# A change to a kernel

A Trainium2 kernel in raw Bass. Each change is traced through the code before it is run; then its result is given, and at the end why.

## The inputs

The reference program's inputs, by name, type and shape:

~~~text
x: float32 [2, 1024, 256]
ctx_1024: float32 [2, 77, 256]
mask_1x1xSxS2_fk0: float32 [1, 1, 1024, 77]
L0_attn_W: float32 [256, 256]
L0_xattn_Wq: float32 [256, 256]
L0_xattn_bq: float32 [256]
L0_xattn_Wk: float32 [256, 256]
L0_xattn_bk: float32 [256]
L0_xattn_Wv: float32 [256, 256]
L0_xattn_bv: float32 [256]
L0_xattn_Wo: float32 [256, 256]
L0_xattn_bo: float32 [256]
L0_ffn_router_ln_scale: float32 [256]
L0_ffn_router_ln_bias: float32 [256]
L0_ffn_router_w: float32 [8, 256]
L0_ffn_router_b: float32 [8]
L0_ffn_expert_ln_scale: float32 [8, 256]
L0_ffn_expert_ln_bias: float32 [8, 256]
L0_ffn_w1: float32 [8, 1024, 256]
L0_ffn_b1: float32 [8, 1024]
L0_ffn_w2: float32 [8, 256, 1024]
L0_ffn_b2: float32 [8, 256]
L1_attn_qK: float32 [256, 256]
L1_attn_qV: float32 [256, 256]
L1_attn_kK: float32 [256, 256]
L1_attn_kV: float32 [256, 256]
L1_attn_vK: float32 [256, 256]
L1_attn_vV: float32 [256, 256]
L1_attn_pK: float32 [256, 256]
L1_attn_pV: float32 [256, 256]
L1_attn_fK: float32 [1024, 256]
L1_attn_fV: float32 [1024, 256]
L1_xattn_norm_w: float32 [256]
L1_xattn_norm_b: float32 [256]
L1_xattn_norm1_w: float32 [256]
L1_xattn_norm1_b: float32 [256]
L1_xattn_Wq: float32 [256, 256]
L1_xattn_bq: float32 [256]
L1_xattn_Wk: float32 [256, 256]
L1_xattn_bk: float32 [256]
L1_xattn_Wv: float32 [256, 256]
L1_xattn_bv: float32 [256]
L1_xattn_Wo: float32 [256, 256]
L1_xattn_bo: float32 [256]
L1_ffn_shared_gate: float32 [512, 256]
L1_ffn_shared_up: float32 [512, 256]
L1_ffn_shared_down: float32 [256, 512]
L1_ffn_gate_w: float32 [8, 256, 512]
L1_ffn_up_w: float32 [8, 256, 512]
L1_ffn_down_w: float32 [8, 512, 256]
L1_ffn_router_w: float32 [8, 256]
L1_ffn_routing_bias: float32 [8]
~~~

## The kernel

This version passes the check below. Parts that the changes do not touch are left out, as marked.

~~~python
import concourse.bass as bass
import numpy as np
from concourse import mybir
from contextlib import ExitStack
F32 = mybir.dt.float32
BF16 = mybir.dt.bfloat16
I32 = mybir.dt.int32
U32 = mybir.dt.uint32
ACT = mybir.ActivationFunctionType
ALU = mybir.AluOpType
AX = mybir.AxisListType
P = 128
B, S, D = 2, 1024, 256
T = B * S // P
TB = S // P
DC = D // P
G = 4
GT = G * P
NG = T // G
GB = TB // G
H, DH = 16, 16
HB = P // DH
S2 = 77
# ... lines 24 to 31 stand in the diff
        return i * self.per + n
def tiles(nc, cx):
    def sb(name, shape, dt=F32):
        return cx.enter_context(nc.sbuf_tensor(name, shape, dt))
    return sb
def ln_stats(dve, stats, mv, sem_var, src, n, eps):
    for j in range(n):
        dve.bn_stats(stats[:, j, :], src[:, j, :])
    dve.drain()
    for j in range(n):
        dve.bn_aggr(mv[:, j, :], stats[:, j, :])
    dve.drain()
    dve.tensor_scalar(mv[:, 0:n, 1], mv[:, 0:n, 1], eps, None, ALU.add).then_inc(sem_var, 1)
def window_attention(nc, X, ident, ps, a, spare, x_loaded, prefetch):
    KW = 2 * P
    PADDED = S + 2 * WIN
    with ExitStack() as cx:
        sb = tiles(nc, cx)
        xT = sb("a_xT", [P, DC, B * PADDED])
        xs = spare[:, 0:B * (TB + 1) * D].rearrange("p (b t d) -> p b t d", b=B, t=TB + 1)
        w = sb("a_w", [P, DC, D])
        band = sb("a_band", [P, KW])
        pad = sb("a_pad", [1, B * PADDED])
        ones = sb("a_ones", [1, P])
        xwT = sb("a_xwT", [P, DC, GT])
        probs = sb("a_probs", [P, 2, KW])
        probsT = sb("a_probsT", [P, 2, 2, P])
        nmax = sb("a_nmax", [P, G])
        total = sb("a_total", [P, G])
        inv = sb("a_inv", [P, G])
        ra = sb("a_ra", [P, G, D])
        y = sb("a_y", [P, G, D])
        stats = sb("a_stats", [P, G, 6])
        mv = sb("a_mv", [P, G, 2])
        rstd = sb("a_rstd", [P, G])
        half = sb("a_half", [P, G])
        def sig(name, per=1):
            return Signal(cx, nc, "a_" + name, per)
        loaded, masks, zeroed = sig("loaded"), sig("masks"), sig("zeroed")
        xw_done, xw_out = sig("xw_done"), sig("xw_out")
        scored, maxed, exped = sig("scored", G), sig("maxed", G), sig("exped", G)
        turned, turned_out = sig("turned", G), sig("turned_out", G)
        mixed, relued, inved = sig("mixed", G), sig("relued", G), sig("inved", G)
        var, rs = sig("var"), sig("rs")
        block = cx.enter_context(nc.Block())
        @block.sync
        def _(sp):
            sp.wait_ge(zeroed.sem, 2)
            for b in range(B):
                sp.dma_start(xT[:, :, b * PADDED + WIN:b * PADDED + WIN + S],
                             a["xT"][:, b * S:(b + 1) * S].rearrange("(k p) t -> p k t", p=P)).then_inc(loaded.sem, 16)
            sp.dma_start(w[:, :, :], a["L0_attn_W"].rearrange("(k p) n -> p k n", p=P)).then_inc(loaded.sem, 16)
            for b in range(B):
                sp.dma_start(xs[WIN:P, b, 0:TB, :], a["x"][b, :, :].rearrange("(t p) d -> p t d", p=P)[0:WIN]).then_inc(loaded.sem, 16)
                sp.dma_start(xs[0:WIN, b, 1:TB + 1, :], a["x"][b, :, :].rearrange("(t p) d -> p t d", p=P)[WIN:P]).then_inc(loaded.sem, 16)
            prefetch(sp)
        @block.gpsimd
        def _(pool):
            pool.memset(xT[:, :, :], 0.0).then_inc(zeroed.sem, 1)
            pool.drain()
            for b in range(B):
                pool.memset(xs[0:WIN, b, 0, :], 0.0)
                pool.drain()
                pool.memset(xs[WIN:P, b, TB, :], 0.0)
                pool.drain()
            pool.memset(half[:, :], -0.5).then_inc(zeroed.sem, 1)
            pool.drain()
            pool.memset(pad[:, :], NEG)
            pool.drain()
            pool.memset(band[:, :], 0.0)
            pool.drain()
            pool.memset(ones[:, :], 1.0)
            for b in range(B):
                pool.drain()
                pool.memset(pad[:, b * PADDED + WIN:b * PADDED + WIN + S], 0.0)
            pool.drain()
            pool.affine_select(out=band[:, :], in_=band[:, :], compare_op=ALU.is_ge, fill=NEG,
                               base=0, pattern=[[1, KW]], channel_multiplier=-1)
            pool.drain()
            pool.affine_select(out=band[:, :], in_=band[:, :], compare_op=ALU.is_ge, fill=NEG,
                               base=2 * WIN, pattern=[[-1, KW]], channel_multiplier=1).then_inc(masks.sem, 1)
            with pool.Fori(0, NG) as i:
                pool.wait_ge(var.sem, var.at(i, 1))
                pool.tensor_tensor(rstd[:, :], mv[:, :, 1], half[:, :], ALU.pow).then_inc(rs.sem, 1)
# ... lines 116 to 167 left out
        def _(act):
            with act.Fori(0, NG) as i:
                act.wait_ge(xw_done.sem, xw_done.at(i, 1))
                nc.scalar.activation(xwT[:, :, :], ps[:, 0:DC, :], ACT.Copy).then_inc(xw_out.sem, 1)
                for step in range(G + 2):
# ... lines 173 to 180 left out
                    if 0 <= j < G:
                        act.wait_ge(mixed.sem, mixed.at(i, j + 1))
                        act.wait_ge(inved.sem, inved.at(i, j + 1))
                        if j == 0:
                            act.wait_ge(rs.sem, rs.at(i, 0))
# ... lines 186 to 188 left out
        def _(dve):
            dve.wait_ge(x_loaded, 16)
            with dve.Fori(0, NG) as i:
# ... lines 192 to 210 left out
                ln_stats(nc.vector, stats, mv, var.sem, y, G, 1e-5)
                dve.wait_ge(rs.sem, rs.at(i, 1))
# ... lines 213 to 216 left out
def cross_attention(nc, X, ident, ps, a, spare, layer):
    first = layer == 0
# ... lines 219 to 221 left out
    with ExitStack() as cx:
        tag = f"x{layer}_"
        sb = tiles(nc, cx)
# ... lines 225 to 255 left out
        def sig(name, per=1):
            return Signal(cx, nc, tag + name, per)
        loaded, masks = sig("loaded"), sig("masks")
        ctx_in, kv_mm, kv_out = sig("ctx_in", 16), sig("kv_mm", 3 if first else 3), sig("kv_out", 3)
        NLN = 1 if first else 2
        var, rs = sig("var", NLN), sig("rs", NLN)
# ... lines 262 to 265 left out
        scored, scored_out, topped, exped, summed, normed = (sig(n, G) for n in ("scored", "scored_out", "topped", "exped", "summed", "normed"))
# ... lines 267 to 273 left out
        block = cx.enter_context(nc.Block())
# ... lines 275 to 303 left out
        def _(pool):
# ... lines 305 to 320 left out
            with pool.Fori(0, B) as b:
# ... lines 322 to 324 left out
                def power(var, rs, i, n):
                    pool.wait_ge(var.sem, var.at(i, n + 1))
                    pool.tensor_tensor(rstd[:, :], mv[:, :, 1], half[:, :], ALU.pow).then_inc(rs.sem, 1)
                def attend(i, h):
                    if not first:
                        power(qvar, qrs, i, 0)
                    for step in range(G + 1):
# ... lines 332 to 340 left out
                        if 0 <= j < G:
                            m = j % 2
                            pool.wait_ge(summed.sem, summed.at(i, j + 1))
                            pool.tensor_tensor(att[:, m], att[:, m], total[:, m, :].unsqueeze(2).broadcast_to((P, H, S2)), ALU.mult).then_inc(normed.sem, 1)
                def finish(i, h):
                    for n in range(NLN):
                        power(var, rs, i, n)
                halves(pool, b, attend, finish)
        @block.tensor
        def _(pe):
            pe.wait_ge(loaded.sem, 16 * NLOAD)
            pe.wait_ge(masks.sem, 1)
            with pe.Fori(0, B) as b:
# ... lines 354 to 370 left out
                def attend(i, h):
# ... lines 372 to 384 left out
                    for step in range(G + 1):
# ... lines 386 to 395 left out
                        if 0 <= j < G:
                            pe.wait_ge(normed.sem, normed.at(i, j + 1))
# ... lines 398 to 451 left out
        def _(dve):
# ... lines 453 to 458 left out
            with dve.Fori(0, B) as b:
# ... lines 460 to 483 left out
                def norm(var, rs, i, n, src, dst):
                    ln_stats(nc.vector, stats, mv, var.sem, src, G, 1e-5)
                    dve.wait_ge(rs.sem, rs.at(i, n + 1))
# ... lines 487 to 552 left out
                def finish(i, h):
# ... lines 554 to 557 left out
                    else:
                        og = o[:, h * G:(h + 1) * G, :]
                        norm(var, rs, i, 0, og, lambda j: xn[:, j, :])
# ... lines 561 to 570 left out
                    norm(var, rs, i, NLN - 1, y, lambda j: X[:, bass.ds(i * G + j, 1), :].rearrange("p a d -> p (a d)"))
                halves(dve, b, attend, finish)
def slot_projections(nc, X, ident, ps, a, scratch, v_all):
    N = D
    SETS = ("q", "k", "v")
    with ExitStack() as cx:
        sb = tiles(nc, cx)
# ... lines 578 to 590 left out
        NS = 3 * G
        def sig(name, per=1):
            return Signal(cx, nc, "d_" + name, per)
        loaded, consts, var, rs = sig("loaded"), sig("consts"), sig("var"), sig("rs")
        h_ready, h_turned, h_out = sig("h_ready"), sig("h_turned"), sig("h_out")
        scored, maxed, exped, normed = sig("scored", NS), sig("maxed", NS), sig("exped", NS), sig("normed", NS)
# ... lines 597 to 599 left out
        stored = {n: sig("stored_" + n, 16) for n in ("q", "k")}
        block = cx.enter_context(nc.Block())
        @block.sync
        def _(sp):
# ... lines 604 to 606 left out
            with sp.Fori(0, NG) as i:
                for n, name in enumerate(("q", "k")):
                    sp.wait_ge(lo_out.sem, lo_out.at(i, n + 1))
                    rows = scratch[name].rearrange("s c p t -> p (s c) t")
                    sp.dma_start(rows[:, :, bass.ds(i * GT, GT)], part[name][:, :, :, :].rearrange("p s c t -> p (s c) t")).then_inc(stored[name].sem, 16)
            for name in ("q", "k"):
                sp.wait_ge(stored[name].sem, 16 * NG)
        @block.gpsimd
        def _(pool):
            pool.memset(half[:, :], -0.5)
            pool.drain()
            with pool.Fori(0, NG) as i:
                pool.wait_ge(var.sem, var.at(i, 1))
                pool.tensor_tensor(rstd[:, :], mv[:, :, 1], half[:, :], ALU.pow).then_inc(rs.sem, 1)
        @block.tensor
        def _(pe):
            pe.wait_ge(loaded.sem, 16 * 6)
            with pe.Fori(0, NG) as i:
# ... lines 625 to 630 left out
                for step in range(NS + 2):
# ... lines 632 to 641 left out
                    if 0 <= n < NS:
                        pe.wait_ge(normed.sem, normed.at(i, n + 1))
# ... lines 644 to 668 left out
        def _(act):
            with act.Fori(0, NG) as i:
                for step in range(NS + 3):
# ... lines 672 to 679 left out
                    if n >= 0 and n % G == G - 1 and n // G < 2:
# ... lines 681 to 683 left out
                        act.wait_ge(stored[name].sem, stored[name].at(i, 0))
# ... lines 685 to 688 left out
        def _(dve):
            flat = X[:, :, :].rearrange("p t d -> p (t d)")
            with dve.Fori(0, NG) as i:
                nc.vector.tensor_copy(xg[:, :, :].rearrange("p g d -> p (g d)"), flat[:, bass.ds(i * (G * D), G * D)])
                dve.drain()
                ln_stats(nc.vector, stats, mv, var.sem, xg, G, 1e-5)
                dve.wait_ge(rs.sem, rs.at(i, 1))
# ... lines 696 to 700 left out
                for step in range(NS + 4):
# ... lines 702 to 713 left out
                    if 0 <= n < NS:
# ... lines 715 to 717 left out
                        nc.vector.tensor_scalar(probs[:, n % 2, :], probs[:, n % 2, :], inv[:, n % 2:n % 2 + 1], None, ALU.mult).then_inc(normed.sem, 1)
# ... lines 719 to 732 left out
def causal_attention(nc, ident, ps, scratch, v_all, o_all, spare):
# ... lines 734 to 741 left out
    with ExitStack() as cx:
        sb = tiles(nc, cx)
# ... lines 744 to 756 left out
        def sig(name, per=1):
            return Signal(cx, nc, "t_" + name, per)
# ... lines 759 to 763 left out
        block = cx.enter_context(nc.Block())
# ... lines 765 to 913 left out
def slot_layers(nc, X, ident, ps, a, o_all, spare):
    NP, NF = 256, 1024
    CP, CF = NP // P, NF // P
    with ExitStack() as cx:
        sb = tiles(nc, cx)
# ... lines 919 to 934 left out
        def sig(name, per=1):
            return Signal(cx, nc, "e_" + name, per)
        loaded, var, rs = sig("loaded"), sig("var", 2), sig("rs", 2)
# ... lines 938 to 940 left out
        turned, turned_out, slotted, added = sig("turned", 2 * G), sig("turned_out", 2 * G), sig("slotted", 2 * G), sig("added", 2 * G)
        block = cx.enter_context(nc.Block())
# ... lines 943 to 947 left out
        def _(pool):
            pool.memset(half[:, :], -0.5)
            pool.drain()
            with pool.Fori(0, NG) as i:
                for n in range(2):
                    pool.wait_ge(var.sem, var.at(i, n + 1))
                    pool.tensor_tensor(rstd[:, :], mv[:, :, 1], half[:, :], ALU.pow).then_inc(rs.sem, 1)
# ... lines 955 to 957 left out
        def _(pe):
            pe.wait_ge(loaded.sem, 16 * 4)
            with pe.Fori(0, NG) as i:
                for l, (ready, done, out, src, dst) in enumerate(((og_ready, o_turned, oT_out, og, oT), (h_ready, h_turned, hT_out, hz, hT))):
# ... lines 962 to 968 left out
                    for step in range(G + 2):
# ... lines 970 to 989 left out
                        if 0 <= j < G:
                            n = l * G + j
                            pe.wait_ge(turned_out.sem, turned_out.at(i, n + 1))
                            if j >= 2:
                                pe.wait_ge(added.sem, added.at(i, n - 1))
# ... lines 995 to 1019 left out
        def _(dve):
            flat = X[:, :, :].rearrange("p t d -> p (t d)")
            oflat = o_all[:, :, :].rearrange("p t d -> p (t d)")
            with dve.Fori(0, NG) as i:
                def norm(n, src, dst):
                    ln_stats(nc.vector, stats, mv, var.sem, src, G, 1e-5)
                    dve.wait_ge(rs.sem, rs.at(i, n + 1))
                    for j in range(G):
                        last = nc.vector.tensor_scalar(dst(j), src[:, j, :], mv[:, j, 0:1], rstd[:, j:j + 1], ALU.subtract, ALU.mult)
                    return last
                nc.vector.tensor_copy(og[:, :, :].rearrange("p g d -> p (g d)"), oflat[:, bass.ds(i * (G * D), G * D)]).then_inc(og_ready.sem, 1)
                nc.vector.tensor_copy(xg[:, :, :].rearrange("p g d -> p (g d)"), flat[:, bass.ds(i * (G * D), G * D)])
                for l, (done, out, dst) in enumerate(((o_turned, oT_out, oT), (h_turned, hT_out, hT))):
                    w = (NP, NF)[l]
                    rest, sums = ((xg, z), (y, y))[l]
                    dve.wait_ge(done.sem, done.at(i, 1))
                    nc.vector.tensor_scalar(dst[:, :, :], ps[:, 0:DC, :], D ** -0.5, None, ALU.mult).then_inc(out.sem, 1)
                    for step in range(G + 2):
                        j = step
                        if j < G:
                            n = l * G + j
                            dve.wait_ge(scored.sem, scored.at(i, n + 1))
                            nc.vector.tensor_reduce(nmax[:, l, j:j + 1], ps[:, pair(l, j):pair(l, j) + 1 + l, :].rearrange("p a n -> p (a n)")[:, 0:w], AX.X, ALU.max,
                                                    negate=True).then_inc(maxed.sem, 1)
                        j = step - 2
                        if 0 <= j < G:
                            n = l * G + j
                            dve.wait_ge(slotted.sem, slotted.at(i, n + 1))
                            nc.vector.reciprocal(inv[:, l, j:j + 1], total[:, l, j:j + 1])
                            dve.drain()
                            nc.vector.scalar_tensor_tensor(out=sums[:, j, :], in0=ps[:, 6 + j % 2, 0:D], scalar=inv[:, l, j:j + 1], in1=rest[:, j, :],
                                                           op0=ALU.mult, op1=ALU.add).then_inc(added.sem, 1)
                    dve.drain()
                    if l == 0:
                        norm(0, z, lambda j: hz[:, j, :]).then_inc(h_ready.sem, 1)
                        nc.vector.tensor_tensor(y[:, :, :], z[:, :, :], xg[:, :, :], ALU.add)
                    else:
                        norm(1, y, lambda j: X[:, bass.ds(i * G + j, 1), :].rearrange("p a d -> p (a d)"))
                dve.drain()
K2 = 2
E8 = 8
def route(nc, X, ident, ps, a, scratch, routing, layer):
    first = layer == 0
    tag = f"r{layer}_"
    lead = 0 if first else T
    NT = routing["tiles"]
    with ExitStack() as cx:
        sb = tiles(nc, cx)
        xn_all = sb(tag + "xn_all", [P, T, D]) if first else X
        xg = sb(tag + "xg", [P, G, D])
        rT = sb(tag + "rT", [P, DC, GT])
        norms = sb(tag + "norms", [P, 2, DC])
        rwT = sb(tag + "rwT", [P, DC, E8])
        rb = sb(tag + "rb", [1, E8])
        ones1 = sb(tag + "ones1", [1, P])
        half = sb(tag + "half", [P, G])
        stats, mv, rstd = sb(tag + "stats", [P, G, 6]), sb(tag + "mv", [P, G, 2]), sb(tag + "rstd", [P, G])
        eight = sb(tag + "eight", [P, E8])
        eight_i = sb(tag + "eight_i", [P, E8], I32)
        before = sb(tag + "before", [P, P])
        every = sb(tag + "every", [P, P])
        starts = sb(tag + "starts", [1, NT])
        starts_i = sb(tag + "starts_i", [1, NT], I32)
        zeros = sb(tag + "zeros", [P, D])
        lg = sb(tag + "lg", [P, G, E8])
        lmax, lsum = sb(tag + "lmax", [P, G]), sb(tag + "lsum", [P, G])
        top = sb(tag + "top", [P, G, E8])
        idx = sb(tag + "idx", [P, G, E8], U32)
        idxf = sb(tag + "idxf", [P, G, K2])
        wsum = sb(tag + "wsum", [P, G])
        chosen = sb(tag + "chosen", [P, K2, T, E8])
        both = sb(tag + "both", [P, T, E8])
        rank = sb(tag + "rank", [P, T, E8])
        prior = sb(tag + "prior", [P, T, E8])
        count = sb(tag + "count", [P, T, E8])
        offset = sb(tag + "offset", [P, E8])
        padded = sb(tag + "padded", [P, E8])
        padded_i = sb(tag + "padded_i", [P, E8], I32)
        ended = sb(tag + "ended", [1, E8])
        prod = sb(tag + "prod", [P, T, E8])
        place = sb(tag + "place", [P, T])
        passed = sb(tag + "passed", [1, NT, E8])
        tile_f = sb(tag + "tile_f", [1, NT])
        weights, places, tile_expert = routing["weights"], routing["places"], routing["tile_expert"]
        def sig(name, per=1):
            return Signal(cx, nc, tag + name, per)
        loaded, consts, var, rs = sig("loaded"), sig("consts"), sig("var"), sig("rs")
# ... lines 1107 to 1113 stand in the diff
        def _(sp):
            routing["load_rest"](sp)
            sp.dma_start(rwT[:, :, :], a[L + "router_w"].rearrange("(k p) e -> p k e", p=P)).then_inc(loaded.sem, 16)
            sp.dma_start(rb[:, :], a[L + ("router_b" if first else "routing_bias")].rearrange("(a n) -> a n", a=1)).then_inc(loaded.sem, 16)
            if first:
                sp.dma_start(norms[:, 0, :], a[L + "router_ln_scale"]).then_inc(loaded.sem, 16)
                sp.dma_start(norms[:, 1, :], a[L + "router_ln_bias"]).then_inc(loaded.sem, 16)
                sp.wait_ge(consts.sem, 1)
                for t in range(scratch["tiles"]):
                    sp.dma_start(scratch["rows"][t * P:(t + 1) * P, :], zeros[:, :]).then_inc(cleared.sem, 16)
            else:
                sp.dma_start(scratch["rows"][0:T * P, :].rearrange("(t p) d -> p t d", p=P), X[:, :, :]).then_inc(kept.sem, 16)
                sp.wait_ge(kept.sem, 16)
        @block.gpsimd
        def _(pool):
            pool.memset(half[:, :], -0.5)
            pool.drain()
            pool.memset(ones1[:, :], 1.0)
            pool.drain()
            pool.memset(every[:, :], 1.0)
            pool.drain()
            pool.memset(before[:, :], 1.0)
            pool.drain()
            pool.affine_select(out=before[:, :], in_=before[:, :], compare_op=ALU.is_ge, fill=0.0, base=-1, pattern=[[1, P]], channel_multiplier=-1)
            pool.drain()
            pool.iota(eight_i[:, :], pattern=[[1, E8]], base=0, channel_multiplier=0)
            pool.drain()
            pool.iota(starts_i[:, :], pattern=[[P, NT]], base=0, channel_multiplier=0)
            pool.drain()
            pool.memset(zeros[:, :], 0.0).then_inc(consts.sem, 1)
            if first:
                with pool.Fori(0, NG) as i:
                    pool.wait_ge(var.sem, var.at(i, 1))
                    pool.tensor_tensor(rstd[:, :], mv[:, :, 1], half[:, :], ALU.pow).then_inc(rs.sem, 1)
                pool.wait_ge(cleared.sem, 16 * scratch["tiles"])
                pool.wait_ge(x_kept.sem, NG)
            pool.wait_ge(placed.sem, 1)
            for t in range(T):
                for k in range(K2):
                    pool.indirect_dma_start(scratch["rows"], bass.IndirectOffsetOnAxis(ap=places[:, t, k:k + 1], axis=0),
                                            xn_all[:, t, :], None).then_inc(scattered.sem, 16)
            pool.wait_ge(scattered.sem, 16 * T * K2)
        @block.tensor
        def _(pe):
            pe.wait_ge(loaded.sem, 16 * (4 if first else 2))
            pe.wait_ge(consts.sem, 1)
            with pe.Fori(0, NG) as i:
                pe.wait_ge(x_ready.sem, x_ready.at(i, 1))
                for j in range(G):
                    for k in range(DC):
                        last = nc.tensor.transpose(ps[:, k, j * P:(j + 1) * P], xg[:, j, k * P:(k + 1) * P], ident[:, :])
                last.then_inc(x_turned.sem, 1)
                pe.wait_ge(r_out.sem, r_out.at(i, 1))
                pe.wait_ge(logits_out.sem, logits_out.at(i, 0))
                for j in range(G):
                    for k in range(DC):
                        nc.tensor.matmul(ps[:, 2, j * E8:(j + 1) * E8], rT[:, k, j * P:(j + 1) * P], rwT[:, k, :], start=(k == 0), stop=False)
                    last = nc.tensor.matmul(ps[:, 2, j * E8:(j + 1) * E8], ones1[:, :], rb[:, :], start=False, stop=True)
                last.then_inc(logits.sem, 1)
            pe.wait_ge(chosen_all.sem, 1)
            flat = both[:, :, :].rearrange("p t e -> p (t e)")
            nc.tensor.matmul(ps[:, 3, 0:T * E8], before[:, :], flat, start=True, stop=True)
            nc.tensor.matmul(ps[:, 4, 0:T * E8], every[:, :], flat, start=True, stop=True).then_inc(counted.sem, 1)
        @block.scalar
        def _(act):
            with act.Fori(0, NG) as i:
                if first:
                    act.wait_ge(x_ready.sem, x_ready.at(i, 1))
                    nc.scalar.activation(xn_all[:, :, :].rearrange("p t d -> p (t d)")[:, bass.ds(i * (G * D), G * D)], xg[:, :, :].rearrange("p g d -> p (g d)"), ACT.Copy).then_inc(x_kept.sem, 1)
                act.wait_ge(lexp_in.sem, lexp_in.at(i, 1))
                nc.scalar.activation(lg[:, :, :], lg[:, :, :], ACT.Exp, scale=1.0 if first else -1.0).then_inc(lexp_out.sem, 1)
        @block.vector
        def _(dve):
            flat = X[:, :, :].rearrange("p t d -> p (t d)")
            dve.wait_ge(consts.sem, 1)
            dve.wait_ge(loaded.sem, 16 * (4 if first else 2))
            nc.vector.tensor_copy(eight[:, :], eight_i[:, :])
            nc.vector.tensor_copy(starts[:, :], starts_i[:, :])
            dve.drain()
            with dve.Fori(0, NG) as i:
# ... lines 1194 to 1196 left out
                if first:
                    dve.drain()
                    ln_stats(nc.vector, stats, mv, var.sem, xg, G, 1e-6)
                    dve.wait_ge(rs.sem, rs.at(i, 1))
# ... lines 1201 to 1241 left out
                nc.vector.tensor_tensor(weights[:, bass.ds(i * G, G), :], top[:, :, 0:K2], wsum[:, :].unsqueeze(2).broadcast_to((P, G, K2)), ALU.mult)
# ... lines 1243 to 1248 left out
            nc.vector.tensor_copy(rank[:, :, :].rearrange("p t e -> p (t e)"), ps[:, 3, 0:T * E8])
            nc.vector.tensor_copy(count[:, :, :].rearrange("p t e -> p (t e)"), ps[:, 4, 0:T * E8])
            nc.vector.memset(prior[:, 0, :], 0.0)
            dve.drain()
            for t in range(1, T):
                nc.vector.tensor_tensor(prior[:, t, :], prior[:, t - 1, :], count[:, t - 1, :], ALU.add)
                dve.drain()
            nc.vector.tensor_tensor(padded[:, :], prior[:, T - 1, :], count[:, T - 1, :], ALU.add)
# ... lines 1257 to 1270 left out
            nc.vector.tensor_tensor(rank[:, :, :], rank[:, :, :], offset[:, :].unsqueeze(1).broadcast_to((P, T, E8)), ALU.add)
            dve.drain()
            for k in range(K2):
# ... lines 1274 to 1277 left out
                nc.vector.tensor_copy(places[:, :, k], place[:, :])
# ... lines 1279 to 1290 left out
def experts(nc, W, ident, ps, a, scratch, routing, layer):
    first = layer == 0
    tag = f"m{layer}_"
    NT = routing["tiles"]
# ... lines 1295 to 1299 left out
    with ExitStack() as cx:
        sb = tiles(nc, cx)
# ... lines 1302 to 1310 left out
        tile_expert = routing["tile_expert"]
        def sig(name, per=1):
            return Signal(cx, nc, tag + name, per)
        loaded = sig("loaded")
        fetched = [sig(f"fetched{m}", 16) for m in range(2)]
# ... lines 1316 to 1318 left out
        stored = [sig(f"stored{m}", 16) for m in range(2)]
        if not first:
            acted = activated
        block = cx.enter_context(nc.Block())
# ... lines 1323 to 1332 left out
        def _(sp):
# ... lines 1334 to 1338 left out
            with sp.Fori(0, NT // 2) as i:
                for m in range(2):
# ... lines 1341 to 1345 left out
                    sp.dma_start(rows[:, m, :], scratch["rows"][bass.ds(n * P, P), :]).then_inc(fetched[m].sem, 16)
        @block.tensor
        def _(pe):
            pe.wait_ge(routing["weights_in"], routing["weights_count"])
            def turn(n, m, fresh):
                pe.wait_ge(fetched[m].sem, n * 8 + 16 - m * 8)
# ... lines 1352 to 1384 left out
                    last = nc.tensor.matmul(ps[:, 1, 0:D], hidT[:, m, c * P:(c + 1) * P], W[:, bass.ds(e * WE + IN + c * D, D)],
                                            start=(c == 0), stop=(c == FC - 1))
                last.then_inc(expert_done.sem, 1)
            steps(pe, begin, step)
        @block.scalar
        def _(act):
            def activate(n, m):
                if first:
                    act.wait_ge(activated.sem, n + 1)
                    nc.scalar.activation(hid[:, m, :], hid[:, m, :], ACT.Gelu).then_inc(acted.sem, 1)
                else:
                    act.wait_ge(hidden.sem, n + 1)
                    nc.scalar.activation(gate[:, m, :], ps[:, 2 + 2 * m, :], ACT.Silu).then_inc(acted_gate.sem, 1)
            def step(n, m, more):
                act.wait_ge(hid_turned.sem, n + 1)
                nc.scalar.activation(hidT[:, m, :], ps[:, 6:6 + FC // 4, :].rearrange("p a n -> p (a n)"), ACT.Copy).then_inc(hidT_out.sem, 1)
                if more or m == 0:
                    activate(n + 1, 1 - m)
                act.wait_ge(out_ready.sem, n + 1)
                act.dma_start(scratch["results"][bass.ds(n * P, P), :], out[:, m, :]).then_inc(stored[m].sem, 16)
            steps(act, lambda: activate(0, 0), step)
            for m in range(2):
                act.wait_ge(stored[m].sem, 16 * (NT // 2))
        @block.vector
        def _(dve):
            if first:
                dve.wait_ge(loaded.sem, 64)
            def take(n, m):
                e = expert_of(dve, n) if first else None
                dve.wait_ge(turned.sem, n + 1)
                dve.wait_ge(hidden.sem, n - 1) if not isinstance(n, int) or n >= 2 else None
                if first:
                    for k in range(DC):
                        last = nc.vector.tensor_scalar(rowsT[:, m, k, :], ps[:, 0, k * P:(k + 1) * P],
                                                       scale[:, :, :].rearrange("p e k -> p (e k)")[:, bass.ds(e * DC + k, 1)],
                                                       shift[:, :, :].rearrange("p e k -> p (e k)")[:, bass.ds(e * DC + k, 1)], ALU.mult, ALU.add)
                else:
                    last = nc.vector.tensor_copy(rowsT[:, m, :, :].rearrange("p k q -> p (k q)"), ps[:, 0, 0:D])
                last.then_inc(rowsT_out.sem, 1)
            def activate(n, m):
                if first:
                    e = expert_of(dve, n)
                    dve.wait_ge(hidden.sem, n + 1)
                    if not isinstance(n, int) or n >= 2:
                        dve.wait_ge(hid_turned.sem, n - 1)
                    nc.vector.tensor_tensor(hid[:, m, :], ps[:, 2 + 2 * m:4 + 2 * m, :].rearrange("p a n -> p (a n)"),
                                            b1[:, :, :].rearrange("p e f -> p (e f)")[:, bass.ds(e * F, F)], ALU.add).then_inc(activated.sem, 1)
                else:
                    dve.wait_ge(acted_gate.sem, n + 1)
                    if not isinstance(n, int) or n >= 2:
                        dve.wait_ge(hid_turned.sem, n - 1)
                    nc.vector.tensor_tensor(hid[:, m, :], ps[:, 3 + 2 * m, :], gate[:, m, :], ALU.mult).then_inc(activated.sem, 1)
            def begin():
                take(0, 0)
                activate(0, 0)
                take(1, 1)
            def step(n, m, more):
                if more or m == 0:
                    activate(n + 1, 1 - m)
                if more:
                    take(n + 2, m)
                e = expert_of(dve, n) if first else None
                dve.wait_ge(expert_done.sem, n + 1)
                dve.wait_ge(stored[m].sem, (n - m) * 8)
                if first:
                    nc.vector.tensor_tensor(out[:, m, :], ps[:, 1, 0:D], b2[:, :, :].rearrange("p e f -> p (e f)")[:, bass.ds(e * D, D)], ALU.add).then_inc(out_ready.sem, 1)
                else:
                    nc.vector.tensor_copy(out[:, m, :], ps[:, 1, 0:D]).then_inc(out_ready.sem, 1)
            steps(dve, begin, step)
def combine(nc, X, scratch, routing, layer, result=None, prefetch=None):
    first = layer == 0
    tag = f"c{layer}_"
    NBUF = 4
    with ExitStack() as cx:
        sb = tiles(nc, cx)
        got = sb(tag + "got", [P, NBUF, K2, D])
        common = None if first else sb(tag + "common", [P, T, D])
        y = sb(tag + "y", [P, T, D])
        half = sb(tag + "half", [P, G])
        stats, mv, rstd = sb(tag + "stats", [P, G, 6]), sb(tag + "mv", [P, G, 2]), sb(tag + "rstd", [P, G])
# ... lines 1465 to 1472 stand in the diff
            if prefetch is not None:
                prefetch(sp)
            if not first:
                sp.dma_start(common[:, :, :], scratch["results"][0:T * P, :].rearrange("(t p) d -> p t d", p=P)).then_inc(shared.sem, 16)
            if result is not None:
                for g in range(NG):
                    sp.wait_ge(normed.sem, g + 1)
                    sp.dma_start(result.rearrange("b (t p) d -> p (b t) d", p=P)[:, g * G:(g + 1) * G, :], X[:, g * G:(g + 1) * G, :]).then_inc(stored.sem, 16)
                sp.wait_ge(stored.sem, 16 * NG)
        @block.gpsimd
        def _(pool):
            pool.memset(half[:, :], -0.5)
            pool.drain()
            def power(g):
                pool.wait_ge(var.sem, g + 1)
                pool.tensor_tensor(rstd[:, :], mv[:, :, 1], half[:, :], ALU.pow).then_inc(rs.sem, 1)
            for t in range(T):
                if t >= NBUF:
                    pool.wait_ge(added.sem, t - NBUF + 1)
                for k in range(K2):
                    pool.indirect_dma_start(got[:, t % NBUF, k, :], None, scratch["results"][0:routing["tiles"] * P, :],
                                            bass.IndirectOffsetOnAxis(ap=places[:, t, k:k + 1], axis=0)).then_inc(fetched[t % NBUF].sem, 16)
                if t % G == G - 1 and t >= G:
                    power(t // G - 1)
            power(NG - 1)
        @block.vector
        def _(dve):
            if not first:
                dve.wait_ge(shared.sem, 16)
                nc.vector.tensor_tensor(X[:, :, :], X[:, :, :], common[:, :, :], ALU.add)
                dve.drain()
            for g in range(NG):
                for j in range(G):
                    t = g * G + j
                    dve.wait_ge(fetched[t % NBUF].sem, 32 * (t // NBUF + 1))
                    nc.vector.scalar_tensor_tensor(out=y[:, t, :], in0=got[:, t % NBUF, 0, :], scalar=weights[:, t, 0:1], in1=X[:, t, :], op0=ALU.mult, op1=ALU.add)
                    dve.drain()
                    nc.vector.scalar_tensor_tensor(out=y[:, t, :], in0=got[:, t % NBUF, 1, :], scalar=weights[:, t, 1:2], in1=y[:, t, :], op0=ALU.mult, op1=ALU.add).then_inc(added.sem, 1)
                dve.drain()
                ln_stats(nc.vector, stats, mv, var.sem, y[:, g * G:(g + 1) * G, :], G, 1e-5)
                dve.wait_ge(rs.sem, g + 1)
                for j in range(G):
                    t = g * G + j
                    last = nc.vector.tensor_scalar(X[:, t, :], y[:, t, :], mv[:, j, 0:1], rstd[:, j:j + 1], ALU.subtract, ALU.mult)
                last.then_inc(normed.sem, 1)
                dve.drain()
def decoder(nc, a, out):
    with ExitStack() as cx:
        X = cx.enter_context(nc.sbuf_tensor("X", [P, T, D], F32))
        ident = cx.enter_context(nc.sbuf_tensor("ident", [P, P], F32))
        ps = cx.enter_context(nc.psum_tensor("ps", [P, 8, 512], F32))
        EARLY, WORDS = 24 * 1024, 32 * 1024
        W = cx.enter_context(nc.sbuf_tensor("experts_w", [P, WORDS], F32))
        spare = W[:, EARLY:WORDS]
        weights = cx.enter_context(nc.sbuf_tensor("weights", [P, T, K2], F32))
        places = cx.enter_context(nc.sbuf_tensor("places", [P, T, K2], U32))
        tile_expert = cx.enter_context(nc.sbuf_tensor("tile_expert", [1, 64], I32))
        QT = T * K2 + E8
        scratch = {
            "tiles": T + QT,
            "rows": nc.dram_tensor("queue_rows", ((T + QT) * P, D), F32).ap(),
            "results": nc.dram_tensor("queue_results", ((T + QT) * P, D), F32).ap(),
            "q": nc.dram_tensor("q_parts", (3, DC, P, B * S), BF16).ap(),
            "k": nc.dram_tensor("k_parts", (3, DC, P, B * S), BF16).ap(),
            "max": nc.dram_tensor("max_parts", (3, 4 * S), BF16).ap(),
# ... lines 1538 to 1543 stand in the diff
            whole = EARLY // words
# ... lines 1545 to 1551 stand in the diff
        route0, route1 = routing(0), routing(1)
        with nc.Block() as block:
            @block.sync
            def _(sp):
                sp.dma_start(X[:, :, :], a["x"].rearrange("b (t p) d -> p (b t) d", p=P)).then_inc(x_loaded, 16)
            @block.gpsimd
            def _(pool):
                pool.memset(ident[:, :], 0.0)
                pool.drain()
                pool.affine_select(out=ident[:, :], in_=ident[:, :], compare_op=ALU.not_equal, fill=1.0,
                                   base=0, pattern=[[-1, P]], channel_multiplier=1)
        window_attention(nc, X, ident, ps, a, spare, x_loaded, route0["load_early"])
        nc.all_engine_barrier()
        cross_attention(nc, X, ident, ps, a, spare, 0)
        nc.all_engine_barrier()
        route(nc, X, ident, ps, a, scratch, route0, 0)
        nc.all_engine_barrier()
        experts(nc, W, ident, ps, a, scratch, route0, 0)
        nc.all_engine_barrier()
        combine(nc, X, scratch, route0, 0, prefetch=route1["load_early"])
        nc.all_engine_barrier()
        with nc.sbuf_tensor("v_all", [P, T, D], F32) as v_all:
            slot_projections(nc, X, ident, ps, a, scratch, v_all)
            nc.all_engine_barrier()
            causal_attention(nc, ident, ps, scratch, v_all, v_all, spare)
            nc.all_engine_barrier()
            slot_layers(nc, X, ident, ps, a, v_all, spare)
            nc.all_engine_barrier()
        cross_attention(nc, X, ident, ps, a, spare, 1)
        nc.all_engine_barrier()
        route(nc, X, ident, ps, a, scratch, route1, 1)
        nc.all_engine_barrier()
        experts(nc, W, ident, ps, a, scratch, route1, 1)
        nc.all_engine_barrier()
        combine(nc, X, scratch, route1, 1, result=out)
        nc.all_engine_barrier()
def features(v):
    return np.ascontiguousarray(np.moveaxis(v.reshape(v.shape[:-1] + (DC, P)), -1, 0))
def chunks(w):
    e, r, n = w.shape
    return w.reshape(e, r // P, P, n).transpose(2, 0, 1, 3).reshape(P, e, -1)
def kernel(**inputs):
    import concourse.bacc as bacc
    from concourse.bass_utils import run_bass_kernel_spmd
    z = {k: np.asarray(v) for k, v in inputs.items()}
    arrays = {k: v for k, v in z.items() if not k.startswith(("L0_ffn_w", "L1_ffn_shared", "L1_ffn_gate", "L1_ffn_up", "L1_ffn_down"))}
    arrays["xT"] = np.ascontiguousarray(z["x"].reshape(B * S, D).T)
    for n in ("L0_xattn_bq", "L0_xattn_bk", "L1_xattn_bq", "L1_xattn_bk", "L1_xattn_norm_w", "L1_xattn_norm_b",
              "L1_xattn_norm1_w", "L1_xattn_norm1_b", "L0_ffn_router_ln_scale", "L0_ffn_router_ln_bias",
              "L0_ffn_expert_ln_scale", "L0_ffn_expert_ln_bias"):
        arrays[n] = features(z[n])
    for n in ("L0_ffn_router_w", "L1_ffn_router_w", "L1_attn_qK", "L1_attn_kK", "L1_attn_vK", "L1_attn_pK", "L1_attn_fK"):
        arrays[n] = np.ascontiguousarray(z[n].T)
    arrays["w_L0"] = np.ascontiguousarray(np.concatenate(
        [chunks(z["L0_ffn_w1"].transpose(0, 2, 1)), chunks(z["L0_ffn_w2"].transpose(0, 2, 1))], 2))
    gate, up, down = (np.concatenate([z["L1_ffn_shared_" + n].T[None], z[f"L1_ffn_{n}_w"]]) for n in ("gate", "up", "down"))
    arrays["w_L1"] = np.ascontiguousarray(np.concatenate([chunks(np.concatenate([gate, up], 2)), chunks(down)], 2))
    nc = bacc.Bacc("TRN2", target_bir_lowering=False, num_devices=1)
    feeds, a = {}, {}
    for n, v in arrays.items():
        v = np.ascontiguousarray(v)
        feeds[f"in_{n}"] = v
        a[n] = nc.dram_tensor(f"in_{n}", v.shape, mybir.dt.from_np(v.dtype), kind="ExternalInput").ap()
    out = nc.dram_tensor("out", (B, S, D), F32, kind="ExternalOutput").ap()
    decoder(nc, a, out)
    r = run_bass_kernel_spmd(nc, [feeds], core_ids=[0])
    return r.results[0]["out"]
~~~

## The check

Each version is built for the chip and then run in the instruction-level simulator with its race detector on. The run must end, and the outputs must be finite and agree with the reference within bounds. A version can fail by a data race, a semaphore race, a deadlock, NaN or inf, wrong values, a read of memory that it has not written, or a refusal by the build. The simulator fills memory that was never written with NaN and refuses most reads of bytes that still belong to an earlier tile.

## Change 1, to the kernel above

~~~diff
--- before.py
+++ after.py
@@ -24,8 +24,8 @@
 WIN = 64
 NEG = -1.0e9
 class Signal:
-    def __init__(self, cx, nc, name, per=1):
-        self.sem = cx.enter_context(nc.semaphore(name))
+    def __init__(self, cx, nc, name, per=1, sem=None):
+        self.sem = sem if sem is not None else cx.enter_context(nc.semaphore(name))
         cx.callback(nc.sync.sem_clear, self.sem)
         self.per = per
     def at(self, i, n):
@@ -1107,7 +1107,8 @@
         x_ready, x_kept, x_turned, r_out, logits, logits_out, lexp_in, lexp_out = (sig(n) for n in
             ("x_ready", "x_kept", "x_turned", "r_out", "logits", "logits_out", "lexp_in", "lexp_out"))
         chosen_all, counted, placed = sig("chosen_all"), sig("counted"), sig("placed")
-        cleared, scattered, kept = sig("cleared"), sig("scattered"), sig("kept")
+        cleared, kept = sig("cleared"), sig("kept")
+        scattered = Signal(cx, nc, "scattered", sem=routing["by_pool"][0])
         block = cx.enter_context(nc.Block())
         L = "L0_ffn_" if first else "L1_ffn_"
         @block.sync
@@ -1465,8 +1466,8 @@
         weights, places = routing["weights"], routing["places"]
         def sig(name, per=1):
             return Signal(cx, nc, tag + name, per)
-        fetched, shared, added, var, rs, normed, stored = (sig(n) for n in ("fetched", "shared", "added", "var", "rs", "normed", "stored"))
-        fetched = [sig(f"fetched{m}") for m in range(NBUF)]
+        shared, added, var, rs, normed, stored = (sig(n) for n in ("shared", "added", "var", "rs", "normed", "stored"))
+        fetched = [Signal(cx, nc, "fetched", sem=routing["by_pool"][1 + m]) for m in range(NBUF)]
         block = cx.enter_context(nc.Block())
         @block.sync
         def _(sp):
@@ -1538,6 +1539,7 @@
         }
         x_loaded = cx.enter_context(nc.semaphore("x_loaded"))
         weights_in = [cx.enter_context(nc.semaphore(f"weights_in{n}")) for n in range(2)]
+        by_pool = [cx.enter_context(nc.semaphore(f"by_pool{n}")) for n in range(5)]
         def routing(layer):
             words = a[f"w_L{layer}"].shape[2]
             experts_in = a[f"w_L{layer}"].shape[1]
@@ -1545,7 +1547,7 @@
             def load(sp, which):
                 for e in which:
                     sp.dma_start(W[:, e * words:(e + 1) * words], a[f"w_L{layer}"][:, e, :]).then_inc(weights_in[layer], 16)
-            return {"weights": weights, "places": places, "tiles": QT + (T if layer else 0),
+            return {"by_pool": by_pool, "weights": weights, "places": places, "tiles": QT + (T if layer else 0),
                     "tile_expert": tile_expert[:, 0:QT + (T if layer else 0)],
                     "weights_in": weights_in[layer], "weights_count": 16 * experts_in,
                     "load_early": lambda sp: load(sp, range(whole)), "load_rest": lambda sp: load(sp, range(whole, experts_in))}
~~~

### Trace

1. The diff, hunk by hunk.
- Hunk 1: `Signal.__init__` takes an optional `sem`; the line `cx.callback(nc.sync.sem_clear, self.sem)` stays and is registered for borrowed semaphores too.
- Hunk 2: in `route`, `scattered` uses `routing["by_pool"][0]` instead of its own semaphore.
- Hunk 3: in `combine`, the unused `fetched` of the first tuple goes; `fetched[0..3]` use `by_pool[1..4]`.
- Hunk 4: `decoder` allocates five semaphores `by_pool0..4` on its outer `cx`.
- Hunk 5: the routing dict carries `by_pool`; both layers get the same list.
No SBUF, PSUM or DRAM buffer, shape or index changes. No instruction is added. One clear per call of `combine` goes, that of the unused `fetched`.

2. Names and indices. Is any index out of range? `by_pool` has 5 entries; `route` takes 0, `combine` takes `1 + m` for `m` in 0..3, so 1..4. `by_pool` is defined above `def routing(layer)`, and `route0, route1 = routing(0), routing(1)` runs later. With `sem` given, the name strings "scattered" and "fetched" are never passed to `nc.semaphore`, so the four equal names allocate nothing. The tuple in hunk 3 has six names on each side. The `fetched` of `experts` is a separate local built with `sig(f"fetched{m}", 16)` and is untouched.

3. Semaphore count. Five semaphores now live for the whole kernel. `route` holds one fewer of its own and `combine` five fewer. The Trainium skill, "Trainium Kernel Development and Optimization", gives 256 hardware semaphores per core. The signal lists of the largest phases are partly left out, so the total cannot be formed; the growth is five.

4. When does the clear run relative to the Block? In `route` the order on `cx` is: tiles, signals with their callbacks, then `block = cx.enter_context(nc.Block())`. An `ExitStack` unwinds in reverse, so the Block closes first, then the callbacks emit `nc.sync.sem_clear`, then `decoder` emits `nc.all_engine_barrier()`. Before the change each signal unwound as clear, then release of the semaphore. Now `by_pool[0]` is cleared between the same two, the Block's close and the barrier, and is not released. The same holds in `combine` for `by_pool[1..4]`. The order of the Block's close, the clears and the barrier is unchanged.

5. `by_pool[0]` in `route`, layer 0. T = 16, K2 = 2. Pool issues `indirect_dma_start(scratch["rows"], ...).then_inc(scattered.sem, 16)` 32 times: 16 after (t=0,k=0), 32 after (0,1), 272 after (8,0), 512 after (15,1), if counted in issue order. Completions may interleave, but the only wait is `pool.wait_ge(scattered.sem, 16 * T * K2)` = 512. Can other increments meet it? 512 is the full sum of all 32 DMAs, so only all of them landed satisfies it. The skill's page "DMA: Bandwidth & Descriptors" warns that partial counts on a shared semaphore can be met by a later DMA; a wait for the total is outside that case. The value is 0 at first use, as nothing earlier touches `by_pool0`.

6. The clear of `by_pool[0]` after layer 0. Can sync clear while an increment is in flight or before Pool's wait passes? Pool's wait for 512 is the last instruction of its part of the Block, so all increments precede the end of Pool's part. The clear is emitted on sync after the Block closes. What the Block's exit emits between engines is not printed. The printed lines show the clear placed after the Block, following the final wait in trace order, with hunk 1 leaving that line as it was.

7. `by_pool[0]` in layer 1. Does the second `route` start from 0? If the clear were missing, the value would be 512 and the wait would pass at once. The clear of step 6 sits on the sync queue before the `nc.all_engine_barrier()` that follows `route(..., route0, 0)`. Several more barriers follow before `route(..., route1, 1)`. Pool's first increment in layer 1 comes after `pool.wait_ge(placed.sem, 1)` inside that later Block. So clear, barrier, increments are ordered: 0 to 512 again, with the same T and K2, then a second clear.

8. `by_pool[1..4]` in `combine`, layer 0. Each tile t adds 2 × 16 = 32 to `fetched[t % 4]`; DVE waits `fetched[t % NBUF].sem >= 32 * (t // NBUF + 1)`.
- t=0..3: slots 0..3, each wait is 32; no Pool wait precedes them.
- t=4: Pool waits `added.sem >= 1`, which DVE posts after its second read of `got[:, 0]`, itself after the wait for 32 on slot 0. Then slot 0 goes 32 to 64; DVE waits 64.
- t=9: Pool waits `added >= 6` (t=5 done), slot 1 goes 64 to 96; DVE waits 32 × 3 = 96.
- t=15: Pool waits `added >= 12` (t=11 done), slot 3 goes 96 to 128; DVE waits 128.
Could a later pair fill an earlier wait? The pair for t+4 is issued only after `added` for t, so at every wait only the two DMAs of that tile are in flight on the slot, and the wait asks for both. Each slot ends at 128.

9. Clear and reuse in `combine`. The last waits, 128 on each slot at t=12..15, are on DVE inside the Block, so every increment has landed before DVE's part ends. The four clears follow the Block's close, then the barrier after `combine(..., route0, 0, ...)`. Layer 1 increments them only in the last `combine`, many barriers later, from 0 with the same counts; `dve.wait_ge(shared.sem, 16)` uses its own semaphore. After layer 1 the clears run once more, then the final barrier, then the outer `cx` releases `by_pool`.

10. Side effect on the other semaphores. Allocation numbers shift, since five are held back from reuse. Does any phase now get a dirty semaphore? Every `Signal` registers its clear, and `x_loaded` and `weights_in` live on the outer `cx` and are never released for reuse by another phase. The removed `fetched` was never incremented or waited on, so dropping its clear removes no ordering. The five shared semaphores are now incremented only by Pool's indirect DMAs, never by a compute instruction or another queue.

11. Weighing. No access to memory moves, no wait value changes, and indices and tuple sizes agree. The riskiest new use is the second round on `by_pool[0]` and `by_pool[1..4]`, where stale 512 or 128 would let the waits pass early and, in `combine`, race on `got`. It is closed by `cx.callback(nc.sync.sem_clear, self.sem)`, kept for borrowed semaphores, together with the `nc.all_engine_barrier()` after each phase. The unprinted exit of the Block is the remaining uncertainty, for the order of clear and last wait. The version is expected to pass.

Verdict before the run: it passes the check (chance of passing: 90 in 100).

### Result

The version failed with a semaphore race.

~~~text
SemaphoreRace: Pool (I-7202) drains, which waits for semaphore $103 by_pool0 to reach 1024, the software DGE's count for the DMAs it queued on it, but the semaphore is at 512 after being decremented or cleared without a dma_reset: on hardware Pool is still waiting (dma_reset the semaphore before clearing it).
~~~

## Trying a fix

Pool's drain waits for by_pool0 to reach 1024, the software DGE's count, while the semaphore stands at 512. Each `route` queues T * K2 = 32 scatters of 16 on it, 512 per layer. Two layers give 1024 in the DGE's count, but `cx.callback(nc.sync.sem_clear, self.sem)` zeroes the borrowed semaphore in between, so it holds only the second 512. Hunk 1 set this off by keeping that line for a borrowed `sem`. The slots by_pool1 to by_pool4 in `combine` have the same slip: 128 per layer, 256 counted. A repair that keeps the sharing can keep value and count equal. Not clearing borrowed semaphores does so and keeps the sharing, using only printed calls. The waits of layer 1 must then start from 512 and 128.

~~~diff
--- before.py
+++ after.py
@@ -27,5 +27,6 @@
     def __init__(self, cx, nc, name, per=1, sem=None):
         self.sem = sem if sem is not None else cx.enter_context(nc.semaphore(name))
-        cx.callback(nc.sync.sem_clear, self.sem)
+        if sem is None:
+            cx.callback(nc.sync.sem_clear, self.sem)
         self.per = per
     def at(self, i, n):
@@ -1154,5 +1155,5 @@
                     pool.indirect_dma_start(scratch["rows"], bass.IndirectOffsetOnAxis(ap=places[:, t, k:k + 1], axis=0),
                                             xn_all[:, t, :], None).then_inc(scattered.sem, 16)
-            pool.wait_ge(scattered.sem, 16 * T * K2)
+            pool.wait_ge(scattered.sem, 16 * T * K2 * (layer + 1))
         @block.tensor
         def _(pe):
@@ -1506,5 +1507,5 @@
                 for j in range(G):
                     t = g * G + j
-                    dve.wait_ge(fetched[t % NBUF].sem, 32 * (t // NBUF + 1))
+                    dve.wait_ge(fetched[t % NBUF].sem, 32 * (layer * (T // NBUF) + t // NBUF + 1))
                     nc.vector.scalar_tensor_tensor(out=y[:, t, :], in0=got[:, t % NBUF, 0, :], scalar=weights[:, t, 0:1], in1=X[:, t, :], op0=ALU.mult, op1=ALU.add)
                     dve.drain()
~~~

With no clear, by_pool0 runs from 0 to 512 to 1024 and each slot from 0 to 128 to 256, matching the DGE's counts. Layer 1 waits for 1024, and for 160, 192, 224 and 256 on each slot, so old increments cannot satisfy them. The new risk is that the five semaphores end nonzero; `x_loaded` and `weights_in` also live on the outer `cx` with no printed clear, so this likely passes. Chance of passing: 90 in 100.

The patched version passed the check.

The run confirms that with the clear gone and the layer 1 waits raised, no drain is left short; the patched version was not run on a chip. It cures the fault, adds no wait and keeps the shared list. It gives up phases that start from 0: waits now depend on `layer`, and the semaphores end at 1024 and 256. No run tested the `scattered` and `fetched` hunks alone. No other printed place needs mending.

## Why change 1 failed

The message states the deciding rule: a Pool drain after later DMAs queued on a cleared semaphore waits for the software DGE's own count of the DMAs queued on it, and a clear without a `dma_reset` leaves that count as it was. By the message Pool would keep waiting on hardware; no chip run shows it.

Before the change the same clear was there, but each `route` and `combine` allocated its own semaphores, so a sum over both layers likely never formed.

The trace in hindsight. Step 7 went wrong: "So clear, barrier, increments are ordered: 0 to 512 again". It assumed that `sem_clear` resets all state tied to the semaphore and checked only the explicit `pool.wait_ge(scattered.sem, 16 * T * K2)`; Pool's drains were never counted as waiters. Step 9 made the same assumption for `by_pool[1..4]`.

Step 10 noted that the five semaphores are "incremented only by Pool's indirect DMAs" and drew nothing from it. Step 4 printed the real change, that `by_pool[0]` "is not released" after its clear, but stopped at the order of the stream.

Step 11 named the clear as the line that closes the risk, when that clear, on a semaphore that Pool queues on again in layer 1, causes the failure. Its "no wait value changes" holds for the explicit waits only. The per-layer sums of 512 and 128 were right, and the patched version uses them as the starting values of layer 1's waits.

To carry over. When a semaphore that Pool's DMAs increment is cleared or decremented and Pool later queues DMAs on it again, add up all increments that Pool has queued on it since its last `dma_reset` and compare the sum with the value it can hold at the Pool drain after the later DMAs. Without a `dma_reset` between the earlier and the later DMAs the two differ by what was taken away.
